# A change to a kernel

A Trainium2 kernel in raw Bass. Each change is traced through the code before it is run; then its result is given, and at the end why.

## The inputs

The reference program's inputs, by name, type and shape:

~~~text
L0_attn_a_x: float32 [8, 512, 128]
L0_attn_a_Wq: float32 [128, 128]
L0_attn_a_Wk: float32 [128, 128]
L0_attn_a_Wv: float32 [128, 128]
L0_attn_a_Wo: float32 [128, 128]
L0_attn_b_W_attn: float32 [384, 128]
L0_attn_b_W_out: float32 [128, 128]
L0_ffn_Ws: float32 [128, 8]
L0_ffn_bs: float32 [8]
L0_ffn_Wg: float32 [8, 128, 344]
L0_ffn_Wu: float32 [8, 128, 344]
L0_ffn_Wd: float32 [8, 344, 128]
L1_attn_a_Wk: float32 [128, 1024]
L1_attn_a_Wv: float32 [128, 1024]
L1_attn_a_Wq: float32 [128, 1024]
L1_attn_a_Wbeta: float32 [128, 16]
L1_attn_a_Wout: float32 [1024, 128]
L1_attn_b_Wq: float32 [128, 128]
L1_attn_b_Wk: float32 [128, 128]
L1_attn_b_Wv: float32 [128, 128]
L1_attn_b_Wp: float32 [128, 128]
L1_attn_b_bp: float32 [128]
L1_attn_b_rel_embed: float32 [256, 128]
L1_ffn_gate_w: float32 [8, 128]
L1_ffn_down_w: float32 [8, 64, 128]
L1_ffn_down_b: float32 [8, 64]
L1_ffn_up_w: float32 [8, 128, 64]
L1_ffn_up_b: float32 [8, 128]
~~~

## The kernel

This version passes the check below. Parts that the changes do not touch are left out, as marked.

~~~python
from contextlib import ExitStack
import concourse.bass as bass
from concourse import mybir
F32 = mybir.dt.float32
BF16 = mybir.dt.bfloat16
ACT = mybir.ActivationFunctionType
ALU = mybir.AluOpType
AX = mybir.AxisListType
P = 128
T = 512
NT = T // P
H = 16
HD = P // H
DM = 64
NC2 = H * DM // P
E = 8
EPS = 1e-5
MASKED = -1e30
Q_PART = [0, 1, 2, 0, 1, 0]
K_PART = [0, 0, 0, 1, 1, 2]
SLOTS = len(Q_PART)
KROWS = SLOTS * HD
G4 = 4
NG = H // G4
BLOCKS = [(0, 0), (0, 1), (0, 2), (0, 3), (1, 1), (1, 2), (1, 3), (3, 3), (2, 2), (2, 3)]
SLOT = {b: n for n, b in enumerate(BLOCKS)}
COLS = len(BLOCKS) * P
JOBS = [[0], [1, 3], [2]]
JOB_AT = [0, 512, 1024]
JOB_N = [512, 512, 256]
LAYERS = ["attn_a", "moe_1", "attn_b", "moe_2", "lin_attn", "adapter_1", "rel_attn", "adapter_2"]
def build(nc, a_x, a_wq, a_wk, a_wv, a_wo, b_wattn, b_wout, m_ws, m_bs, m_wg, m_wu, m_wd,
          l_wk, l_wv, l_wq, l_wbeta, l_wout, r_wq, r_wk, r_wv, r_wp, r_bp, r_rel,
          d_gate, d_dw, d_db, d_uw, d_ub, out):
    B = a_x.shape[0]
    F = m_wg.shape[2]
    FT = [(j * P, min(P, F - j * P)) for j in range((F + P - 1) // P)]
    NF = len(FT)
    BN = d_dw.shape[1]
    KD = E * BN // P
    assert (a_x.shape[1], a_x.shape[2]) == (T, P) and r_rel.shape[0] == 2 * P and 2 * BN == P
    with ExitStack() as ctx:
        def sb(name, shape, dt=F32):
            return ctx.enter_context(nc.sbuf_tensor(name, shape, dt))
        def sem(name):
            return ctx.enter_context(nc.semaphore(name))
# ... lines 47 to 52 left out
        half = sb("half", [P, 1])
        spread_q = sb("spread_q", [P, 3, H // 2, 2, 8, HD], BF16)
        spread_k = sb("spread_k", [P, 3, H // 2, 2, 8, HD], BF16)
        pick_max = sb("pick_max", [P, G4, P], BF16)
        head_of = sb("head_of", [P, H])
        pair_of = sb("pair_of", [P, 2])
        before = sb("before", [P, E, E])
# ... lines 60 to 89 left out
        WORK = 29800
        work = sb("work", [P, WORK])
        def part(at, shape, dt=F32):
# ... lines 93 to 105 left out
        NSTAGE = 3 + 1 + 4 + 2 + KD + KD
        stage, at = part(0, [NSTAGE, P])
        stage_gate, at = part(at, [P])
        q_st, at = part(0, [H // 2, T], BF16)
        k_st, at = part(at, [H // 2, T], BF16)
        ring_at = at
        res, at = part(ring_at, [2, T])
        k_parts, at = part(at, [3, T], BF16)
        q_parts, at = part(ring_at + 3072, [3, T + 2], BF16)
        qk_part = lambda w, n: (q_parts[:, n, 1:T + 1], k_parts[:, n, :])[w]
        prob, at = part(at, [2, COLS])
        neg_max, at = part(at, [2, NT, G4])
        max_res, at = part(at, [2, NT, G4])
        max_part, at = part(at, [2, NT, 4 * G4], BF16)
        rden, at = part(at, [2, NT, G4])
        IC = 16
        q_masked0, _ = part(ring_at, [2, IC, NT * H], BF16)
        q_masked1, at = part(ring_at + 2 * T + 3 * T // 2, [2, IC, NT * H], BF16)
# ... lines 124 to 127 left out
        sc, at = part(at2, [H, len(BLOCKS), P])
        r_neg_max, at = part(at, [2, NT])
        r_rden, at = part(at, [2, NT, G4])
        silu, at = part(0, [2, T])
        hidden, at = part(at, [2, NF, T])
        lg, at = part(at, [NT, E])
        gt, at = part(at, [NT, E, E])
        eq, at = part(at, [NT, E, E])
        rank, at = part(at, [NT, E])
        top, at = part(at, [NT])
        lgd, at = part(at, [NT, E])
        ex, at = part(at, [NT, E])
        mix, at = part(at, [NT, E])
        tot, at = part(at, [NT])
        l_qT, at = part(0, [NC2, T])
        l_kT, at = part(at, [NC2, T])
        l_k, at = part(at, [NT, H * DM])
        l_v, at = part(at, [NT, H * DM])
        l_vk, at = part(at, [NT, H * DM])
        l_sq, at = part(at, [2, T])
        l_sqk, at = part(at, [2, 512])
        l_wt, at = part(at, [2, 2, NT, P])
        l_st, at = part(at, [2, NT - 1, P])
        l_tmp, at = part(at, [2, NT, P])
        l_beta, at = part(at, [NT, H])
        l_ssum, at = part(at, [2, NT, H])
        l_rec, at = part(at, [2, NT, H])
        l_inv, at = part(at, [2, NT, H])
        pooled, at = part(0, [1])
        pool_rep, at = part(at, [P])
        d_hid, at = part(at, [KD, T])
        d_up, at = part(at, [KD, P])
        d_lg, at = part(at, [E])
        d_negm, at = part(at, [1])
        d_ex, at = part(at, [E])
        d_z, at = part(at, [1])
        d_gt, at = part(at, [E, E])
        d_eq, at = part(at, [E, E])
        d_rank, at = part(at, [E])
        d_w, at = part(at, [E])
        d_s, at = part(at, [1])
        d_w4, at = part(at, [KD])
        d_wT, at = part(at, [P])
        psum = ctx.enter_context(nc.psum_tensor("banks", [P, 8, 512], F32))
        def bank(n):
            return psum[:, n, :]
        loaded = sem("loaded")
        experts_in = sem("expert_weights_loaded")
# ... lines 176 to 184 left out
        x_free = sem("x_free")
        step = sem("vector_step")
        x_done = sem("layer_done")
        normed = sem("norm_stats")
# ... lines 189 to 194 left out
        a_res = sem("attn_part_rest")
        a_mid = sem("attn_part_mid")
        a_lo = sem("attn_part_lo")
        a_v = sem("attn_values")
        a_spread = sem("attn_spread")
        a_qst = sem("attn_q_stacked")
        a_kst = sem("attn_k_stacked")
        a_s1 = sem("attn_scores_rows")
        a_max = sem("attn_row_max")
        a_mparts = sem("attn_max_parts")
        a_maxT = sem("attn_max_transposed")
        a_mrow = sem("attn_max_rows")
        a_s2 = sem("attn_scores_columns")
# ... lines 208 to 284 left out
        CONSTS = 6 + 2 * SLOTS + 3 + 4
        ROW_JOBS = [(3, 2, 0), (2, 3, 0), (0, 3, 3 * P), (1, 4, 0)]
# ... lines 287 to 319 left out
            def turn(b, last):
                if not last:
                    sp.wait_ge(x_done, 2)
                    sp.dma_start(x_next[:, :, :], x_rows[b + 1]).then_inc(x_in, 16)
                sp.wait_ge(x_done, 16)
                sp.dma_start(out_rows[b], x[:, :, :]).then_inc(x_out, 16)
                sp.wait_ge(ended, 4)
                sp.sem_clear(turn_sems)
                sp.nop().then_inc(started, 1)
                sp.wait_ge(x_out, 16 * b + 16)
                if not last:
                    sp.nop().then_inc(x_free, 1)
# ... lines 332 to 334 left out
        def pool_norm(eng, n):
            for t in range(NT):
                eng.wait_ge(normed, 12 * n + (5, 8, 11, 12)[t])
                eng.tensor_tensor(rstd[:, t:t + 1], rstd[:, t:t + 1], half[:, 0:1],
                                  ALU.pow).then_inc(rstd_ok, 1)
        def mask_q(eng, c, n):
            src = q_parts[:, n, 0:T].rearrange("p (t i) -> p i t", t=NT)[:, IC * c:IC * c + IC, :]
            return eng.tensor_tensor(q_masked[c % 2][:, n, :, :].rearrange("p i (t h) -> p i t h", t=NT),
                                     src.unsqueeze(3).to_broadcast([P, IC, NT, H]),
                                     head_of[:, :].unsqueeze(1).unsqueeze(1).to_broadcast([P, IC, NT, H]),
                                     ALU.mult)
        def pool_rel(eng):
            def mask(c):
                if c % 2 == 0:
                    return
                if c == 1:
                    eng.wait_ge(r_shift, 1)
                    eng.wait_ge(a_lo, 6)
                else:
                    eng.wait_ge(r_rel_ok, 2 * (IC // 8) * (c - 1))
                mask_q(eng, c, 1).then_inc(r_qmp, 1)
# ... lines 356 to 438 left out
                pool_norm(eng, 5)
                pool_norm(eng, 6)
                pool_rel(eng)
                pool_norm(eng, 7)
                eng.nop().then_inc(ended, 1)
                eng.wait_ge(started, b + 1)
        def spread_bank(n, i):
            return (4 if n == 2 else 3) + i % 4
        def act_norm(eng, n):
            half_T = T // 2
            for i in range(2):
                eng.wait_ge(xn_T, 2 * n + i + 1)
                cols = slice(half_T * i, half_T * i + half_T)
                m = eng.activation(xnT[:, cols], bank(6 + i)[:, cols], ACT.Copy)
            m.then_inc(xnT_ok, 1)
        def act_parts(eng, n, scale):
            eng.wait_ge(a_proj, 3 * n + 1)
            eng.activation(qk_part(0, 0), bank(0), ACT.Copy, scale=scale).then_inc(a_hi, 1)
            eng.wait_ge(a_proj, 3 * n + 2)
            eng.activation(qk_part(1, 0), bank(1), ACT.Copy).then_inc(a_hi, 1)
            for w in range(2):
                eng.wait_ge(a_res, 2 * n + w + 1)
                eng.activation(qk_part(w, 1), res[:, w, :], ACT.Copy).then_inc(a_mid, 1)
        def act_stack(eng, n, g):
            eng.wait_ge(a_spread, H * n + 2 * g + 1)
            eng.activation(q_st[:, g, :], bank(spread_bank(n, 2 * g)), ACT.Copy).then_inc(a_qst, 1)
        def group_columns(eng, n, G, bk):
            eng.wait_ge(a_pv, H * n + G4 * (G + 1))
            if G >= 1:
                eng.wait_ge(a_rows, NG * n + G)
            eng.activation(xnT[:, :], bank(bk), ACT.Copy).then_inc(a_cols, 1)
        def act_attn(eng, n, scale):
            act_parts(eng, n, scale)
            for g in range(H // 2):
                act_stack(eng, n, g)
            def max_rows(G):
                eng.wait_ge(a_maxT, NG * n + G + 1)
                if G >= 2:
                    eng.wait_ge(a_s2, 3 * (H * n + G4 * (G - 1)))
                eng.activation(neg_maxT[0:3 * G4, G % 2, :], bank(6 + G % 2)[0:3 * G4, 0:T // 2].bitcast(BF16),
                               ACT.Copy).then_inc(a_mrow, 1)
            max_rows(0)
            for h in range(H):
                if h >= 2:
                    eng.wait_ge(a_pv, H * n + h - 1)
                for j in range(3):
                    if j == 0 and h % G4 == G4 - 1 and h < H - 1:
                        max_rows(h // G4 + 1)
                    eng.wait_ge(a_s2, 3 * (H * n + h) + j + 1)
                    eng.activation(prob[:, h % 2, JOB_AT[j]:JOB_AT[j] + JOB_N[j]],
                                   bank(3 + j)[:, 0:JOB_N[j]], ACT.Exp).then_inc(a_prob, 1)
                if h % G4 == 0 and h > 0:
                    group_columns(eng, n, h // G4 - 1, 6 + (h // G4 - 1) % 2)
            group_columns(eng, n, NG - 1, 6 + (NG - 1) % 2)
            eng.wait_ge(a_oT, n + 1)
            eng.activation(xnT[:, :], bank(0), ACT.Copy).then_inc(a_oTs, 1)
        def act_moe(eng, n):
            eng.wait_ge(m_lgd, n + 1)
            eng.activation(ex[:, :, :], lgd[:, :, :], ACT.Exp).then_inc(m_ex, 1)
            for i in range(E * NF):
                w = FT[i % NF][1]
                eng.wait_ge(m_g, E * NF * n + i + 1)
                if i >= 2:
                    eng.wait_ge(m_h, E * NF * n + i - 1)
                eng.activation(silu[0:w, i % 2, :], bank(i % 2)[0:w, :], ACT.Silu).then_inc(m_silu, 1)
        def act_lin(eng):
# ... lines 505 to 507 left out
            for i in range(2 * NC2):
                dst = (l_qT, l_kT)[i % 2][:, i // 2, :]
                eng.wait_ge(l_pq, i + 1)
                eng.activation(dst, bank(i % 2), ACT.Copy).then_inc(l_qk, 1)
                if i % 2 == 0:
                    eng.wait_ge(l_qk, i + 1)
# ... lines 514 to 518 left out
            def columns(c):
                eng.wait_ge(l_oT, c + 1)
                eng.activation(l_kT[:, c, :], bank(6 + c % 2), ACT.Copy).then_inc(l_oTs, 1)
            for c in range(NC2):
                eng.wait_ge(l_stp, c + 1)
                if c >= 2:
                    eng.wait_ge(l_o, c - 1)
                else:
                    eng.wait_ge(l_zero, 1)
                for r in range(2):
                    own = slice(DM * r, DM * r + DM)
                    i = eng.activation(l_st[own, c % 2, :, own],
                                       bank(2 + c % 2)[own, 0:(NT - 1) * P].rearrange("p (u d) -> p u d", d=P)[:, :, own],
                                       ACT.Copy)
                i.then_inc(l_sts, 1)
                if c >= 2:
# ... lines 535 to 537 left out
        def act_adapter(eng, n):
            eng.wait_ge(d_lgs, n + 1)
            eng.activation(d_ex[:, :], d_lg[:, :], ACT.Exp, bias=d_negm[:, 0:1],
                           accum_out=d_z[:, 0:1]).then_inc(d_exs, 1)
            for k in range(KD):
                eng.wait_ge(d_dn, KD * n + k + 1)
                eng.activation(d_hid[:, k, :], bank(k), ACT.Gelu, bias=down_b[:, k:k + 1]).then_inc(d_hs, 1)
            eng.wait_ge(d_wTp, n + 1)
            eng.activation(d_wT[0:E, :], bank(5)[0:E, 0:P], ACT.Copy).then_inc(d_wTs, 1)
        def act_rel(eng):
            act_parts(eng, 2, float(HD) ** -0.5)
            act_stack(eng, 2, 0)
            act_stack(eng, 2, 1)
            for i in range(P // 8):
                q8 = slice(8 * i, 8 * i + 8)
                eng.wait_ge(r_rel_ok, 2 * i + 2)
                v = bank((2 * i + 1) % 4).rearrange("p (i t h) -> p h t i", i=8, t=NT)
                eng.activation(sc[:, :, 1:10:4, q8], v[:, :, 1:4, :], ACT.Copy)
                eng.activation(sc[:, :, 3, q8], v[:, :, 3, :], ACT.Copy).then_inc(r_odd, 1)
                eng.wait_ge(r_even, i + 1)
                v = bank((2 * i) % 4).rearrange("p (i t h) -> p h t i", i=8, t=NT)
                eng.activation(sc[:, :, 2:7:4, q8], v[:, :, 2:4, :], ACT.Copy).then_inc(r_late, 1)
                if i % 2 == 0 and i // 2 + 2 < H // 2:
                    act_stack(eng, 2, i // 2 + 2)
            def exps(h):
                at = {0: 0, 1: P, 2: 3 * P, 3: 6 * P}
                if h >= 2:
                    eng.wait_ge(r_pT, 3 * (h - 1))
                for n, (t, bk, col) in enumerate(ROW_JOBS):
                    eng.wait_ge(r_max, 4 * h + (3 if n == 1 else n + 1))
                    eng.activation(r_prob[:, h % 2, at[t]:at[t] + (t + 1) * P],
                                   bank(bk)[:, col:col + (t + 1) * P], ACT.Exp,
                                   bias=r_neg_max[:, h % 2, t:t + 1]).then_inc(r_p, 1)
            def columns(h):
                for j in range(2):
                    eng.wait_ge(r_pT, 3 * h + j + 1)
                    if h >= 2:
                        eng.wait_ge(a_pv, 2 * H + h - 1)
                    eng.activation(r_probT[:, h % 2, JOB_AT[j]:JOB_AT[j] + JOB_N[j]],
                                   bank(5 + (3 * h + j) % 2)[:, 0:JOB_N[j]], ACT.Copy).then_inc(r_pTa, 1)
            for i in range(1, H + 3):
                if i - 3 >= G4 and (i - 3) % G4 == 0:
                    group_columns(eng, 2, (i - 3) // G4 - 1, 7)
                if 2 <= i <= H + 1:
                    columns(i - 2)
                if i <= H:
                    exps(i - 1)
            group_columns(eng, 2, NG - 1, 7)
            eng.wait_ge(a_oT, 3)
            eng.activation(xnT[:, :], bank(0), ACT.Copy).then_inc(a_oTs, 1)
        @block.scalar
        def _(eng):
# ... lines 590 to 609 left out
        def pe_norm(eng, n):
            for t in range(NT):
                eng.wait_ge(xn_ok, 4 * n + t + 1)
                m = eng.transpose(bank(6 + t // 2)[:, P * t:P * t + P], xn[:, t, :], ident[:, :])
                if t % 2 == 1:
                    m.then_inc(xn_T, 1)
        def pe_project(eng, n, w):
            eng.wait_ge(xnT_ok, (0, 2, 6)[n] + 1)
            eng.matmul(bank(0), w[:, 0, :], xnT[:, :], start=True, stop=True).then_inc(a_proj, 1)
            eng.matmul(bank(1), w[:, 1, :], xnT[:, :], start=True, stop=True).then_inc(a_proj, 1)
            for t in range(NT):
                m = eng.matmul(bank(2)[:, P * t:P * t + P], xnT[:, P * t:P * t + P], w[:, 2, :],
                               start=True, stop=True)
            m.then_inc(a_proj, 1)
        def pe_spread(eng, n, i):
            g, w2 = i // 2, i % 2
            if i >= 4:
                eng.wait_ge((a_qst, a_kst)[w2], H // 2 * n + g - 1)
            for x_part in range(3):
                if g == 0:
                    eng.wait_ge((a_hi, a_mid, a_lo)[x_part], 2 * n + w2 + 1)
                spread = (spread_q, spread_k)[w2][:, x_part, g].rearrange("p r s d -> p (r s d)")
                m = eng.matmul(bank(spread_bank(n, i)), spread, qk_part(w2, x_part),
                               start=(x_part == 0), stop=(x_part == 2))
            m.then_inc(a_spread, 1)
        def weigh_columns(eng, bk, h, p_cols):
            row = 32 * (h % G4)
            for s in range(NT):
                at = P * SLOT[(s, s)]
                m = eng.matmul(bank(bk)[row:row + HD + 1, P * s:T], values[:, s, h, :],
                               p_cols[:, h % 2, at:at + T - P * s], start=(s == 0), stop=(s == NT - 1))
            m.then_inc(a_pv, 1)
        def group_rows(eng, n, G, bk):
            eng.wait_ge(a_cols, NG * n + G + 1)
            for t in range(NT):
                m = eng.transpose(bank(bk)[:, P * t:P * t + P], xnT[:, P * t:P * t + P], ident[:, :])
            m.then_inc(a_rows, 1)
# ... lines 647 to 658 left out
                    m.then_inc(a_y, 1)
        def rows_of(G):
            return ([[(hh, 3, 0)] for hh in range(G4)] + [[(hh, 2, 0)] for hh in range(G4)] +
                    [[(r, t, 0), (r + 2, t, (t + 1) * P)] for t in (1, 0) for r in range(2)])
        NROW = len(rows_of(0))
        AHEAD = 7
        FIRST_ROWS = [range(2 * i, 2 * i + 2) for i in range(NROW // 2)]
        def stacked(st, h, cols):
            r = h % 2
            return st[64 * r:64 * r + KROWS, h // 2, cols]
        def pe_attn(eng, n, w):
            pe_project(eng, n, w)
            def score_rows(G, jobs):
                for i in jobs:
                    k = NROW * G + i
                    if k == 2:
                        eng.wait_ge(a_v, n + 1)
                    if k >= 3:
                        eng.wait_ge(a_max, NROW * NG * n + k - 2)
                    for hh, t, col in rows_of(G)[i]:
                        h, N = G4 * G + hh, (t + 1) * P
                        eng.wait_ge(a_qst, H // 2 * n + h // 2 + 1)
                        eng.wait_ge(a_kst, H // 2 * n + h // 2 + 1)
                        eng.matmul(bank(k % 3)[:, col:col + N], stacked(q_st, h, slice(P * t, P * t + P)),
                                   stacked(k_st, h, slice(0, N)), start=True, stop=False)
                        m = eng.matmul(bank(k % 3)[:, col + N - P:col + N], identb[:, :], mask_qk[:, :],
                                       start=False, stop=True)
                    m.then_inc(a_s1, 1)
            def max_columns(G):
                eng.wait_ge(a_mparts, NG * n + G + 1)
                if G >= 2:
                    eng.wait_ge(a_o, NG * n + G - 1)
                for t in range(NT):
                    m = eng.transpose(bank(6 + G % 2)[0:3 * G4, P // 2 * t:P // 2 * (t + 1)].bitcast(BF16),
                                      max_part[:, G % 2, t, 0:3 * G4], identb[:, :])
                m.then_inc(a_maxT, 1)
            def score_columns(h):
# ... lines 696 to 698 left out
                for j in range(3):
# ... lines 700 to 702 left out
                    for s in JOBS[j]:
                        N = T - P * s
                        eng.matmul(bank(3 + j)[:, col:col + N], stacked(k_st, h, slice(P * s, P * s + P)),
                                   stacked(q_st, h, slice(P * s, T)), start=True, stop=False)
                        eng.matmul(bank(3 + j)[:, col:col + P], identb[:, :], mask_kq[:, :],
                                   start=False, stop=False)
                        m = eng.matmul(bank(3 + j)[:, col:col + N], pick_max[:, hh, :],
                                       neg_maxT[:, G % 2, P * s:T], start=False, stop=True)
                        col += N
                    m.then_inc(a_s2, 1)
            def weigh(h):
                G, hh = h // G4, h % G4
                eng.wait_ge(a_prob, 3 * (H * n + h + 1))
                weigh_columns(eng, 6 + G % 2, h, prob)
            for g in range(H // 2):
                pe_spread(eng, n, 2 * g)
                pe_spread(eng, n, 2 * g + 1)
                if g >= 2:
                    score_rows(0, FIRST_ROWS[g - 2])
            score_rows(1, range(0, 3))
            max_columns(0)
            score_rows(1, range(3, AHEAD))
            for h in range(H):
                G = h // G4
                score_columns(h)
                if h % G4 == 0 and G + 1 < NG:
                    score_rows(G + 1, range(AHEAD, NROW))
                if h % G4 == 1 and G >= 1:
                    group_rows(eng, n, G - 1, 6 + (G - 1) % 2)
                if h % G4 >= 2 and G + 2 < NG:
                    score_rows(G + 2, (range(0, 3), range(3, AHEAD))[h % G4 - 2])
                if h % G4 == 2 and G + 1 < NG:
                    max_columns(G + 1)
                if h >= 1:
# ... lines 737 to 747 left out
            def down(e):
                eng.wait_ge(m_h, NF * (E * n + e + 1))
                if e >= 2:
                    eng.wait_ge(m_acc, E * n + e - 1)
                for t in range(NT):
                    for j, (_, w) in enumerate(FT):
                        m = eng.matmul(bank(4 + e % 2)[:, P * t:P * t + P],
                                       hidden[0:w, e % 2, j, P * t:P * t + P], wd[0:w, e, j, :],
                                       start=(j == 0), stop=(j == NF - 1))
                m.then_inc(m_y, 1)
# ... lines 758 to 778 left out
            def sum_squares(i):
                eng.wait_ge(l_sqr, i + 1)
                for t in range(NT):
                    at = H * t + 2 * i
                    m = eng.matmul(bank(5)[:, at:at + 2], l_sq[:, i % 2, P * t:P * t + P], pair_of[:, :],
                                   start=True, stop=True)
                m.then_inc(l_ss, 1)
# ... lines 786 to 797 left out
            def scores(c):
                for r in range(2):
                    h = 2 * c + r
                    if h >= 2:
                        eng.wait_ge(l_wts, h - 1)
                    else:
                        eng.wait_ge(l_qk, 2 * NC2)
                    for t in range(NT):
                        m = eng.matmul(bank(r)[:, P * t:P * t + P], l_kT[64 * r:64 * r + 64, c, P * t:P * t + P],
                                       l_qT[64 * r:64 * r + 64, c, P * t:P * t + P], start=True, stop=True)
                    m.then_inc(l_sc, 1)
            def states(c):
                eng.wait_ge(l_vks, c + 1)
                if c >= 2:
                    eng.wait_ge(l_sts, c - 1)
                else:
                    eng.wait_ge(l_kv, 2 * NC2)
                for u in range(NT - 1):
                    m = eng.matmul(bank(2 + c % 2)[:, P * u:P * u + P], l_k[:, u + 1, P * c:P * c + P],
                                   l_vk[:, u + 1, P * c:P * c + P], start=True, stop=True)
                m.then_inc(l_stp, 1)
# ... lines 819 to 835 left out
            def transposes(c):
                eng.wait_ge(l_os, c + 1)
                if c >= 2:
                    eng.wait_ge(l_oTs, c - 1)
                for t in range(NT):
                    m = eng.transpose(bank(6 + c % 2)[:, P * t:P * t + P], l_v[:, t, P * c:P * c + P], ident[:, :])
                m.then_inc(l_oT, 1)
# ... lines 843 to 875 left out
                if t % 2 == 1:
                    m.then_inc(d_y, 1)
        def pe_rel(eng, w):
            pe_project(eng, 2, w)
            eng.wait_ge(a_res, 6)
            eng.wait_ge(a_v, 3)
            for i in range(4):
                pe_spread(eng, 2, i)
            for i in range(P // 8):
                for par in range(2):
                    k = 2 * i + par
                    if i >= 2:
                        eng.wait_ge((r_even, r_odd)[par], i - 1)
                    if i >= 2 and par == 0:
                        eng.wait_ge(r_late, i - 1)
                    c = 8 * i // IC
# ... lines 892 to 895 left out
                        first = (P * par - q) % (2 * P)
                        for n, (rp, qp) in enumerate([(0, 0), (0, 1), (1, 0)]):
                            m = eng.matmul(bank(k % 4)[:, 64 * (q % 8):64 * (q % 8) + 64],
                                           relT[:, rp, first:first + P], q_masked[c % 2][:, qp, q % IC, :],
                                           start=(n == 0), stop=(n == 2))
                    m.then_inc(r_rel_ok, 1)
                if i + 4 < H:
                    pe_spread(eng, 2, i + 4)
            def qk(h, j):
                k = 3 * h + j
                if k >= 2:
                    eng.wait_ge(r_sum, k - 1)
                else:
                    eng.wait_ge(r_even, P // 8)
                    eng.wait_ge(r_late, P // 8)
                    eng.wait_ge(r_odd, P // 8)
                    eng.wait_ge(a_qst, 3 * H // 2)
                    eng.wait_ge(a_kst, 3 * H // 2)
                col = 0
                for s in JOBS[j]:
                    N = T - P * s
                    eng.matmul(bank(k % 2)[:, col:col + N], stacked(k_st, h, slice(P * s, P * s + P)),
                               stacked(q_st, h, slice(P * s, T)), start=True, stop=False)
                    m = eng.matmul(bank(k % 2)[:, col:col + P], identb[:, :], mask_kq[:, :],
                                   start=False, stop=True)
                    col += N
                m.then_inc(r_main, 1)
            def rows(h):
                eng.wait_ge(r_sum, 3 * (h + 1))
                for i, (t, bk, col) in enumerate(ROW_JOBS):
                    if h >= 1 and i != 2:
                        eng.wait_ge(r_p, 4 * (h - 1) + (1, 3, 3, 4)[i])
                    for s in range(t + 1):
                        m = eng.transpose(bank(bk)[:, col + P * s:col + P * s + P], sc[:, h, SLOT[(s, t)], :],
                                          ident[:, :])
                    if i != 1:
                        m.then_inc(r_sT, 1)
            def columns(h, j):
                at = {0: 0, 1: P, 2: 3 * P, 3: 6 * P}
                k = 3 * h + j
                if j == 0:
                    eng.wait_ge(r_p, 4 * (h + 1))
                    if h >= G4 + 2 and h % G4 == 2:
                        eng.wait_ge(a_o, 2 * NG + h // G4)
                if k >= 2:
                    h2, j2 = (k - 2) // 3, (k - 2) % 3
                    if j2 < 2:
                        eng.wait_ge(r_pTa, 2 * h2 + j2 + 1)
                    else:
                        eng.wait_ge(r_pTv, h2 + 1)
                first = JOB_AT[j] // P
# ... lines 947 to 951 left out
            def weigh(h):
                G, hh = h // G4, h % G4
                eng.wait_ge(r_pTa, 2 * h + 2)
                eng.wait_ge(r_pTv, h + 1)
                if hh == 0 and G >= 1:
                    eng.wait_ge(a_cols, 2 * NG + G)
                weigh_columns(eng, 7, h, r_probT)
# ... lines 959 to 1008 left out
        def _(eng):
            steps = [0]
            def link(ins):
                steps[0] += 1
                ins.then_inc(step, 1)
                eng.wait_ge(step, steps[0])
            def flat(n):
                return bank(n).rearrange("p (t d) -> p t d", t=NT)
# ... lines 1017 to 1040 left out
            def add_to_x(bk, done, n, src=x):
                def half(i):
                    eng.wait_ge(done, 2 * n + i + 1)
                    tiles = slice(2 * i, 2 * i + 2)
                    eng.tensor_tensor(x[:, tiles, :], src[:, tiles, :],
                                      bank(bk + i)[:, 0:2 * P].rearrange("p (t d) -> p t d", t=2),
                                      ALU.add).then_inc(x_done, 1)
                half(0)
                return lambda: half(1)
            def parts_of_qk(n, scale):
                for w in range(2):
                    eng.wait_ge(a_hi, 2 * n + w + 1)
                    eng.scalar_tensor_tensor(out=res[:, w, :], in0=bank(w), scalar=(scale, 1.0)[w],
                                             in1=qk_part(w, 0), op0=ALU.mult,
                                             op1=ALU.subtract).then_inc(a_res, 1)
                if n == 2:
                    eng.memset(q_parts[:, 0:2, 0:1], 0.0).then_inc(r_shift, 1)
                for w in range(2):
                    eng.wait_ge(a_res, 2 * n + w + 1)
                    eng.wait_ge(a_mid, 2 * n + w + 1)
                    eng.tensor_tensor(qk_part(w, 2), res[:, w, :], qk_part(w, 1),
                                      ALU.subtract).then_inc(a_lo, 1)
                eng.wait_ge(a_proj, 3 * n + 3)
                eng.tensor_copy(values[:, :, :, 0:HD], bank(2).rearrange("p (t h d) -> p t h d", t=NT, h=H))\
                   .then_inc(a_v, 1)
            def stack_k(n, g):
                eng.wait_ge(a_spread, H * n + 2 * g + 2)
                eng.tensor_copy(k_st[:, g, :], bank(spread_bank(n, 2 * g + 1))).then_inc(a_kst, 1)
            def heads_out(n, G, bk, inv):
                eng.wait_ge(a_rows, NG * n + G + 1)
                o = bank(bk).rearrange("p (t h d) -> p t h d", t=NT, h=G4)
                link(eng.reciprocal(inv[:, G % 2, :, :].unsqueeze(3), o[:, :, :, HD:HD + 1]))
                eng.tensor_tensor(
                    xn[:, :, HD * G4 * G:HD * G4 * (G + 1)].rearrange("p t (h d) -> p t h d", h=G4),
                    o[:, :, :, 0:HD], inv[:, G % 2, :, :].unsqueeze(3).to_broadcast([P, NT, G4, HD]),
                    ALU.mult).then_inc(a_o, 1)
            def attn(n, scale):
                parts_of_qk(n, scale)
                def row_max(G, jobs):
                    for i in jobs:
                        k = NROW * (NG * n + G) + i
                        eng.wait_ge(a_s1, k + 1)
                        job = rows_of(G)[i]
                        hh, t, _ = job[0]
                        src = bank((NROW * G + i) % 3)[:, 0:len(job) * (t + 1) * P]
                        src = src.rearrange("p (h k) -> p h k", h=len(job))
                        hs = slice(hh, hh + 2 * len(job) - 1, 2)
                        eng.tensor_reduce(neg_max[:, G % 2, t, hs], src, AX.X, ALU.max,
                                          negate=True).then_inc(a_max, 1)
                def split_max(G):
                    b = G % 2
                    eng.wait_ge(a_max, NROW * (NG * n + G + 1))
                    hi, mid, lo = (max_part[:, b, :, G4 * p:G4 * p + G4] for p in range(3))
                    link(eng.tensor_copy(hi, neg_max[:, b, :, :]))
                    link(eng.tensor_tensor(max_res[:, b, :, :], neg_max[:, b, :, :], hi, ALU.subtract))
                    link(eng.tensor_copy(mid, max_res[:, b, :, :]))
                    eng.tensor_tensor(lo, max_res[:, b, :, :], mid, ALU.subtract).then_inc(a_mparts, 1)
                for g in range(H // 2):
                    stack_k(n, g)
                    if g >= 2:
                        row_max(0, FIRST_ROWS[g - 2])
                split_max(0)
                row_max(1, range(AHEAD))
                for G in range(NG):
                    if G + 1 < NG:
                        row_max(G + 1, range(AHEAD, NROW))
                        split_max(G + 1)
                    if G >= 1:
                        heads_out(n, G - 1, 6 + (G - 1) % 2, rden)
                    if G + 2 < NG:
                        row_max(G + 2, range(AHEAD))
                heads_out(n, NG - 1, 6 + (NG - 1) % 2, rden)
                if n == 0:
                    eng.wait_ge(x_free, 1)
                return add_to_x(1, a_y, n, x if n else x_next)
            def moe(n):
                eng.wait_ge(m_logit, n + 1)
# ... lines 1118 to 1192 left out
                def scale_values(c):
                    src = l_v[:, :, P * c:P * c + P].rearrange("p t (r d) -> p t r d", r=2)
                    dst = l_vk[:, :, P * c:P * c + P].rearrange("p t (r d) -> p t r d", r=2)
                    eng.tensor_tensor(dst, src,
                                      l_inv[:, 1, :, 2 * c:2 * c + 2].unsqueeze(3).to_broadcast([P, NT, 2, DM]),
                                      ALU.mult).then_inc(l_vks, 1)
                def mask_scores(c):
                    for r in range(2):
                        h = 2 * c + r
                        eng.wait_ge(l_sc, h + 1)
                        if c >= 2:
                            eng.wait_ge(l_o, c - 1)
                        eng.tensor_tensor(l_wt[:, c % 2, r, :, :], flat(r),
                                          keep_ge[:, :].unsqueeze(1).to_broadcast([P, NT, P]),
                                          ALU.mult).then_inc(l_wts, 1)
                def sum_states(c):
                    eng.wait_ge(l_sts, c + 1)
                    s = [l_st[:, c % 2, u, :] for u in range(NT - 1)]
                    link(eng.tensor_tensor(s[1], s[1], s[2], ALU.add))
                    eng.tensor_tensor(s[0], s[0], s[1], ALU.add).then_inc(l_sums, 1)
                def scale_out(c):
                    eng.wait_ge(l_o, c + 1)
                    if c >= 2:
                        eng.wait_ge(l_os, c - 1)
                    o = bank(4 + c % 2).rearrange("p (t r d) -> p t r d", t=NT, r=2)
                    dst = l_tmp[:, c % 2, :, :].rearrange("p t (r d) -> p t r d", r=2)
                    eng.tensor_tensor(dst, o,
                                      l_inv[:, 0, :, 2 * c:2 * c + 2].unsqueeze(3).to_broadcast([P, NT, 2, DM]),
                                      ALU.mult).then_inc(l_ts, 1)
# ... lines 1222 to 1232 left out
            def adapter(n):
# ... lines 1234 to 1261 left out
                i.then_inc(d_ups, 1)
                return add_to_x(4, d_y, n)
            def rel():
                parts_of_qk(2, float(HD) ** -0.5)
                def mask(c):
                    if c == 0:
                        eng.wait_ge(r_shift, 1)
                        eng.wait_ge(a_lo, 6)
                    if c >= 2:
                        eng.wait_ge(r_rel_ok, 2 * (IC // 8) * (c - 1))
                    mask_q(eng, c, 0).then_inc(r_qm, 1)
                    if c % 2 == 0:
                        mask_q(eng, c, 1).then_inc(r_qm, 1)
                mask(0)
                stack_k(2, 0)
                mask(1)
                stack_k(2, 1)
                for i in range(P // 8):
                    eng.wait_ge(r_rel_ok, 2 * i + 1)
                    v = bank((2 * i) % 4).rearrange("p (i t h) -> p h t i", i=8, t=NT)
                    q8 = slice(8 * i, 8 * i + 8)
                    eng.tensor_copy(sc[:, :, 0:9:4, q8], v[:, :, 0:3, :])
                    eng.tensor_copy(sc[:, :, 7, q8], v[:, :, 3, :]).then_inc(r_even, 1)
                    if i % 2 == 1:
                        if i // 2 + 2 < P // IC:
                            mask(i // 2 + 2)
                            stack_k(2, i // 2 + 2)
                eng.wait_ge(r_late, P // 8)
                eng.wait_ge(r_odd, P // 8)
                eng.wait_ge(r_even, P // 8)
                eng.wait_ge(r_diag, 4 * (P // IC))
                def add(h, j):
                    k = 3 * h + j
                    eng.wait_ge(r_main, k + 1)
                    b = JOB_AT[j] // P
                    v = sc[:, h, b:b + JOB_N[j] // P, :].rearrange("p b i -> p (b i)")
                    eng.tensor_tensor(v, v, bank(k % 2)[:, 0:JOB_N[j]], ALU.add).then_inc(r_sum, 1)
                def row_max(h):
                    for i, (t, bk, col) in enumerate(ROW_JOBS):
                        eng.wait_ge(r_sT, 3 * h + (1, 2, 2, 3)[i])
                        eng.tensor_reduce(r_neg_max[:, h % 2, t:t + 1], bank(bk)[:, col:col + (t + 1) * P], AX.X,
                                          ALU.max, negate=True).then_inc(r_max, 1)
                def column(h):
                    eng.wait_ge(r_pT, 3 * h + 3)
                    if h >= 2:
                        eng.wait_ge(a_pv, 2 * H + h - 1)
                    eng.tensor_copy(r_probT[:, h % 2, JOB_AT[2]:JOB_AT[2] + JOB_N[2]],
                                    bank(5 + (3 * h + 2) % 2)[:, 0:JOB_N[2]]).then_inc(r_pTv, 1)
                for i in range(H + 2):
# ... lines 1311 to 1313 left out
                    if 1 <= i <= H:
                        row_max(i - 1)
                    if i < H:
                        add(i, 2)
# ... lines 1318 to 1368 left out
_INS = ['L0_attn_a_x', 'L0_attn_a_Wq', 'L0_attn_a_Wk', 'L0_attn_a_Wv', 'L0_attn_a_Wo', 'L0_attn_b_W_attn',
# ... lines 1370 to 1373 left out
def kernel(**inputs):
# ... lines 1375 to 1380 left out
    for name in _INS:
        a = _np.ascontiguousarray(inputs[name])
        arrays[f"in_{name}_dram"] = a
        args.append(nc.dram_tensor(f"in_{name}_dram", a.shape, _mybir.dt.from_np(a.dtype), kind="ExternalInput").ap())
    shape = arrays["in_L0_attn_a_x_dram"].shape
    args.append(nc.dram_tensor("out_0_dram", shape, _mybir.dt.float32, kind="ExternalOutput").ap())
# ... lines 1387 to 1390 left out
~~~

## The check

Each version is built for the chip and then run in the instruction-level simulator with its race detector on. The run must end, and the outputs must be finite and agree with the reference within bounds. A version can fail by a data race, a semaphore race, a deadlock, NaN or inf, wrong values, a read of memory that it has not written, or a refusal by the build. The simulator fills memory that was never written with NaN and refuses most reads of bytes that still belong to an earlier tile.

## Change 1, to the kernel above

~~~diff
--- before.py
+++ after.py
@@ -20,6 +20,7 @@
 K_PART = [0, 0, 0, 1, 1, 2]
 SLOTS = len(Q_PART)
 KROWS = SLOTS * HD
+PAIRS = [0, 2, 1, 3, 4, 6, 5, 7]
 G4 = 4
 NG = H // G4
 BLOCKS = [(0, 0), (0, 1), (0, 2), (0, 3), (1, 1), (1, 2), (1, 3), (3, 3), (2, 2), (2, 3)]
@@ -198,7 +199,8 @@
         a_v = sem("attn_values")
         a_spread = sem("attn_spread")
         a_qst = sem("attn_q_stacked")
-        a_kst = sem("attn_k_stacked")
+        a_kst = sem("attn_k_stacked_vec")
+        a_ksa = sem("attn_k_stacked_act")
         a_s1 = sem("attn_scores_rows")
         a_max = sem("attn_row_max")
         a_mparts = sem("attn_max_parts")
@@ -442,6 +444,15 @@
                 pool_norm(eng, 7)
                 eng.nop().then_inc(ended, 1)
                 eng.wait_ge(started, b + 1)
+        def spread_job(w, at):
+            return 4 * (at // 2) + 2 * w + at % 2
+        def wait_stacked(eng, n, w, at):
+            if w == 0:
+                eng.wait_ge(a_qst, H // 2 * n + at + 1)
+            elif n == 2 or at < 2:
+                eng.wait_ge(a_kst, 2 * n + at + 1)
+            else:
+                eng.wait_ge(a_ksa, (H // 2 - 2) * n + at - 1)
         def spread_bank(n, i):
             return (4 if n == 2 else 3) + i % 4
         def act_norm(eng, n):
@@ -459,9 +470,11 @@
             for w in range(2):
                 eng.wait_ge(a_res, 2 * n + w + 1)
                 eng.activation(qk_part(w, 1), res[:, w, :], ACT.Copy).then_inc(a_mid, 1)
-        def act_stack(eng, n, g):
-            eng.wait_ge(a_spread, H * n + 2 * g + 1)
-            eng.activation(q_st[:, g, :], bank(spread_bank(n, 2 * g)), ACT.Copy).then_inc(a_qst, 1)
+        def act_stack(eng, n, w, at):
+            i = spread_job(w, at)
+            eng.wait_ge(a_spread, H * n + i + 1)
+            eng.activation((q_st, k_st)[w][:, PAIRS[at], :], bank(spread_bank(n, i)),
+                           ACT.Copy).then_inc((a_qst, a_ksa)[w], 1)
         def group_columns(eng, n, G, bk):
             eng.wait_ge(a_pv, H * n + G4 * (G + 1))
             if G >= 1:
@@ -469,8 +482,12 @@
             eng.activation(xnT[:, :], bank(bk), ACT.Copy).then_inc(a_cols, 1)
         def act_attn(eng, n, scale):
             act_parts(eng, n, scale)
-            for g in range(H // 2):
-                act_stack(eng, n, g)
+            for at in range(0, H // 2, 2):
+                act_stack(eng, n, 0, at)
+                act_stack(eng, n, 0, at + 1)
+                if at >= 2:
+                    act_stack(eng, n, 1, at)
+                    act_stack(eng, n, 1, at + 1)
             def max_rows(G):
                 eng.wait_ge(a_maxT, NG * n + G + 1)
                 if G >= 2:
@@ -546,8 +563,8 @@
             eng.activation(d_wT[0:E, :], bank(5)[0:E, 0:P], ACT.Copy).then_inc(d_wTs, 1)
         def act_rel(eng):
             act_parts(eng, 2, float(HD) ** -0.5)
-            act_stack(eng, 2, 0)
-            act_stack(eng, 2, 1)
+            act_stack(eng, 2, 0, 0)
+            act_stack(eng, 2, 0, 1)
             for i in range(P // 8):
                 q8 = slice(8 * i, 8 * i + 8)
                 eng.wait_ge(r_rel_ok, 2 * i + 2)
@@ -557,8 +574,9 @@
                 eng.wait_ge(r_even, i + 1)
                 v = bank((2 * i) % 4).rearrange("p (i t h) -> p h t i", i=8, t=NT)
                 eng.activation(sc[:, :, 2:7:4, q8], v[:, :, 2:4, :], ACT.Copy).then_inc(r_late, 1)
-                if i % 2 == 0 and i // 2 + 2 < H // 2:
-                    act_stack(eng, 2, i // 2 + 2)
+                if i % 4 == 2 and (i + 2) // 2 < H // 2:
+                    act_stack(eng, 2, 0, (i + 2) // 2)
+                    act_stack(eng, 2, 0, (i + 2) // 2 + 1)
             def exps(h):
                 at = {0: 0, 1: P, 2: 3 * P, 3: 6 * P}
                 if h >= 2:
@@ -621,17 +639,22 @@
                 m = eng.matmul(bank(2)[:, P * t:P * t + P], xnT[:, P * t:P * t + P], w[:, 2, :],
                                start=True, stop=True)
             m.then_inc(a_proj, 1)
-        def pe_spread(eng, n, i):
-            g, w2 = i // 2, i % 2
-            if i >= 4:
-                eng.wait_ge((a_qst, a_kst)[w2], H // 2 * n + g - 1)
+        def pe_spread(eng, n, step):
+            w2 = step % 2
+            places = [2 * (step // 2), 2 * (step // 2) + 1]
+            if step >= 2:
+                wait_stacked(eng, n, w2, places[1] - 2)
             for x_part in range(3):
-                if g == 0:
+                if step < 2:
                     eng.wait_ge((a_hi, a_mid, a_lo)[x_part], 2 * n + w2 + 1)
-                spread = (spread_q, spread_k)[w2][:, x_part, g].rearrange("p r s d -> p (r s d)")
-                m = eng.matmul(bank(spread_bank(n, i)), spread, qk_part(w2, x_part),
-                               start=(x_part == 0), stop=(x_part == 2))
-            m.then_inc(a_spread, 1)
+                for at in places:
+                    g = PAIRS[at]
+                    rows = slice(32 * (g // 2), 32 * (g // 2) + 32)
+                    spread = (spread_q, spread_k)[w2][rows, x_part, g].rearrange("p r s d -> p (r s d)")
+                    m = eng.matmul(bank(spread_bank(n, spread_job(w2, at))), spread,
+                                   qk_part(w2, x_part)[rows, :], start=(x_part == 0), stop=(x_part == 2))
+                    if x_part == 2:
+                        m.then_inc(a_spread, 1)
         def weigh_columns(eng, bk, h, p_cols):
             row = 32 * (h % G4)
             for s in range(NT):
@@ -662,7 +685,6 @@
                     [[(r, t, 0), (r + 2, t, (t + 1) * P)] for t in (1, 0) for r in range(2)])
         NROW = len(rows_of(0))
         AHEAD = 7
-        FIRST_ROWS = [range(2 * i, 2 * i + 2) for i in range(NROW // 2)]
         def stacked(st, h, cols):
             r = h % 2
             return st[64 * r:64 * r + KROWS, h // 2, cols]
@@ -677,8 +699,8 @@
                         eng.wait_ge(a_max, NROW * NG * n + k - 2)
                     for hh, t, col in rows_of(G)[i]:
                         h, N = G4 * G + hh, (t + 1) * P
-                        eng.wait_ge(a_qst, H // 2 * n + h // 2 + 1)
-                        eng.wait_ge(a_kst, H // 2 * n + h // 2 + 1)
+                        for w2 in range(2):
+                            wait_stacked(eng, n, w2, PAIRS.index(h // 2))
                         eng.matmul(bank(k % 3)[:, col:col + N], stacked(q_st, h, slice(P * t, P * t + P)),
                                    stacked(k_st, h, slice(0, N)), start=True, stop=False)
                         m = eng.matmul(bank(k % 3)[:, col + N - P:col + N], identb[:, :], mask_qk[:, :],
@@ -714,11 +736,10 @@
                 G, hh = h // G4, h % G4
                 eng.wait_ge(a_prob, 3 * (H * n + h + 1))
                 weigh_columns(eng, 6 + G % 2, h, prob)
-            for g in range(H // 2):
-                pe_spread(eng, n, 2 * g)
-                pe_spread(eng, n, 2 * g + 1)
-                if g >= 2:
-                    score_rows(0, FIRST_ROWS[g - 2])
+            for step in range(H // 2):
+                pe_spread(eng, n, step)
+                if step >= 4:
+                    score_rows(0, range(3 * (step - 4), 3 * (step - 3)))
             score_rows(1, range(0, 3))
             max_columns(0)
             score_rows(1, range(3, AHEAD))
@@ -879,8 +900,8 @@
             pe_project(eng, 2, w)
             eng.wait_ge(a_res, 6)
             eng.wait_ge(a_v, 3)
-            for i in range(4):
-                pe_spread(eng, 2, i)
+            pe_spread(eng, 2, 0)
+            pe_spread(eng, 2, 1)
             for i in range(P // 8):
                 for par in range(2):
                     k = 2 * i + par
@@ -899,8 +920,8 @@
                                            relT[:, rp, first:first + P], q_masked[c % 2][:, qp, q % IC, :],
                                            start=(n == 0), stop=(n == 2))
                     m.then_inc(r_rel_ok, 1)
-                if i + 4 < H:
-                    pe_spread(eng, 2, i + 4)
+                if i % 2 == 1 and i // 2 + 2 < H // 2:
+                    pe_spread(eng, 2, i // 2 + 2)
             def qk(h, j):
                 k = 3 * h + j
                 if k >= 2:
@@ -909,8 +930,8 @@
                     eng.wait_ge(r_even, P // 8)
                     eng.wait_ge(r_late, P // 8)
                     eng.wait_ge(r_odd, P // 8)
-                    eng.wait_ge(a_qst, 3 * H // 2)
-                    eng.wait_ge(a_kst, 3 * H // 2)
+                    wait_stacked(eng, 2, 0, H // 2 - 1)
+                    wait_stacked(eng, 2, 1, H // 2 - 1)
                 col = 0
                 for s in JOBS[j]:
                     N = T - P * s
@@ -1063,9 +1084,10 @@
                 eng.wait_ge(a_proj, 3 * n + 3)
                 eng.tensor_copy(values[:, :, :, 0:HD], bank(2).rearrange("p (t h d) -> p t h d", t=NT, h=H))\
                    .then_inc(a_v, 1)
-            def stack_k(n, g):
-                eng.wait_ge(a_spread, H * n + 2 * g + 2)
-                eng.tensor_copy(k_st[:, g, :], bank(spread_bank(n, 2 * g + 1))).then_inc(a_kst, 1)
+            def stack_k(n, at):
+                i = spread_job(1, at)
+                eng.wait_ge(a_spread, H * n + i + 1)
+                eng.tensor_copy(k_st[:, PAIRS[at], :], bank(spread_bank(n, i))).then_inc(a_kst, 1)
             def heads_out(n, G, bk, inv):
                 eng.wait_ge(a_rows, NG * n + G + 1)
                 o = bank(bk).rearrange("p (t h d) -> p t h d", t=NT, h=G4)
@@ -1095,10 +1117,9 @@
                     link(eng.tensor_tensor(max_res[:, b, :, :], neg_max[:, b, :, :], hi, ALU.subtract))
                     link(eng.tensor_copy(mid, max_res[:, b, :, :]))
                     eng.tensor_tensor(lo, max_res[:, b, :, :], mid, ALU.subtract).then_inc(a_mparts, 1)
-                for g in range(H // 2):
-                    stack_k(n, g)
-                    if g >= 2:
-                        row_max(0, FIRST_ROWS[g - 2])
+                stack_k(n, 0)
+                stack_k(n, 1)
+                row_max(0, range(NROW))
                 split_max(0)
                 row_max(1, range(AHEAD))
                 for G in range(NG):
@@ -1285,7 +1306,9 @@
                     if i % 2 == 1:
                         if i // 2 + 2 < P // IC:
                             mask(i // 2 + 2)
-                            stack_k(2, i // 2 + 2)
+                    if i % 4 == 3 and (i + 1) // 2 < H // 2:
+                        stack_k(2, (i + 1) // 2)
+                        stack_k(2, (i + 1) // 2 + 1)
                 eng.wait_ge(r_late, P // 8)
                 eng.wait_ge(r_odd, P // 8)
                 eng.wait_ge(r_even, P // 8)
~~~

### Trace

1. The hunks, in the diff's order.
 - `PAIRS = [0, 2, 1, 3, 4, 6, 5, 7]` maps a place to a head pair.
 - `a_kst` gets a new name string, and a new semaphore `a_ksa` is added.
 - `spread_job` and `wait_stacked` are new helpers over `a_qst`, `a_kst` and `a_ksa`.
 - `act_stack` takes `w, at` and may now write `k_st` from ScalarE.
 - `act_attn` stacks all of q, and k at places 2 to 7.
 - `act_rel` stacks two q places when `i % 4 == 2`.
 - `pe_spread` does two places per step, each contracting 32 rows, into banks 3..6 (n=0,1) or 4..7 (n=2).
 - `FIRST_ROWS` is removed; `score_rows` waits through `wait_stacked`; its jobs for G=0 go three per step from step 4.
 - `pe_rel` calls steps 0 and 1, then steps 2..7 on odd `i`; `qk` uses `wait_stacked`.
 - VectorE `stack_k` takes a place. `attn` keeps only places 0 and 1, then `row_max(0, range(NROW))`. `rel` stacks two places when `i % 4 == 3`.

2. Job numbers. `4 * (at // 2) + 2 * w + at % 2`: step 0 (w=0, places 0,1) gives jobs 0,1; step 3 (w=1, places 2,3) gives 6,7; step 7 gives 14,15. Each step gives 2·step and 2·step+1, in the order of the two `m.then_inc(a_spread, 1)`. Eight steps give 16 = H per layer, so `H * n + i + 1` names the right matmul. TensorE matmuls complete in program order by the Trainium skill's TensorE page, so the count is sound.

3. Do 32 rows hold all the data? HD = 8, so pair g uses rows 16g..16g+15, and `32 * (g // 2)` gives the block containing them. g=2 uses 32..47 in block 32..63; g=7 uses 112..127 in block 96..127. Both operands start at 0/32/64/96, legal row tiles. The contents of `spread_q` are left out, but a head's own rows are in the slice.

4. Do two row tiles write one bank at once? In a step the pair is (0,2), (1,3), (4,6) or (5,7), whose blocks differ, and the jobs differ by one, so the banks differ: step 0 writes 3 and 4, step 1 writes 5 and 6. Each bank sees one row tile over its three `x_part` matmuls. Reuse comes two steps later, behind `wait_stacked(eng, n, w2, places[1] - 2)`.

5. Those reuse waits, for n=0. Step 2 waits `a_qst >= 2`; step 3 `a_kst >= 2`; step 4 `a_qst >= 4`; step 5 `a_ksa >= 2` (place 3: 6·0+3-1); step 6 `a_qst >= 6`; step 7 `a_ksa >= 4`. ScalarE order is q0 q1, q2 q3 k2 k3, q4 q5 k4 k5, q6 q7 k6 k7. k2 needs step 3, which needs VectorE's two stacks, which need only step 1. No cycle. For n=1 the bases are 8, 2 and 6, matching 8 + 2 + 6 increments per layer. Each semaphore has one incrementing engine.

6. Rel layer, n=2. `a_kst` starts at 4 and reaches 12; `wait_stacked(eng, 2, 1, 7)` asks 4+8=12. `a_qst` reaches 24 and is asked for 24. PE steps 2..7 come after i = 1,3,5,7,9,11. ScalarE stacks at i=2 (step 2), 6 (step 4), 10 (step 6); VectorE at i=3 (step 3), 7 (step 5), 11 (step 7). Step 7 waits `a_kst >= 10`, given by VectorE at i=7. Every producer precedes its consumer, so there is no deadlock here.

7. Operand waits in `score_rows`. G=0 heads 0..3 have pairs 0,0,1,1, so places 0 and 2: `a_qst >= 8n+3`, `a_kst >= 2n+1`, `a_ksa >= 6n+1`. G=1 has pairs 2 and 3, so places 1 and 3, with at most `a_ksa >= 6n+2`. Both are issued by step 3, before the first call at step 4. Jobs 0..2, 3..5, 6..8, 9..11 cover NROW = 12. Job 3 waits for `a_max` 1, which VectorE gives after its two stacks. No cycle. Banks 0..2 are freed by the `a_lo` waits of steps 0 and 1 and by `a_v` at k=2.

8. Who frees the last use of each spread bank? The last jobs are 12 (q6, bank 3), 13 (q7, bank 4), 14 (k6, bank 5) and 15 (k7, 3 + 15 % 4 = bank 6). All four are now read by ScalarE in `act_attn`. No later `pe_spread` of that layer waits for them: step 7 stops at `a_ksa >= 6n+4`, which is k5.

9. The next PE writer of bank 6 is `max_columns(0)`, called after `score_rows(1, range(0, 3))`: `eng.transpose(bank(6 + G % 2)[0:3 * G4, ...]...)` with G=0, partitions 0..11, columns 0..255. Its only wait is `eng.wait_ge(a_mparts, NG * n + G + 1)`; the other is for `G >= 2`. Does `a_mparts` imply that k7 was read? VectorE raises it in `split_max(0)`, after `row_max(0, ...)`, whose waits are `a_s1` from PE. In `attn` VectorE waits nothing from ScalarE after the parts.

10. Before this change `stack_k(n, 7)` read bank 6 on VectorE ahead of `split_max(0)`, so `a_mparts` covered it. The move to ScalarE removed that cover. Could another PE wait give it? `score_rows(0)` and `score_rows(1, 0..2)` wait for places 0, 2, 1 and 3, at most `a_ksa >= 6n+2`; their `a_max` waits come from VectorE; step 7 gives 6n+4. k7 needs 6n+6. All PE lines from `pe_spread` to `max_columns(0)` are printed, and none asks for it.

11. The accesses meet: ScalarE's `eng.activation(k_st[:, 7, :], bank(6), ...)` reads all 128 partitions and 512 columns; the transposes write rows 0..11 of that bank. They touch the same bytes in the same bank and quadrant, with nothing ordering the read before the write, in n=0 and n=1. The PSUM page of the Trainium skill calls such a pair on one bank and quadrant at one time a collision and says the chip does not arbitrate.

12. Banks 3, 4 and 5 are next written by `score_columns(0)`. Its opening waits are left out, so they are not judged; `max_rows(0)`, after all the stacking on ScalarE, could cover them through `a_mrow`. Whether `turn_sems` includes `a_ksa` is also left out.

13. Weighing: shapes, counts, row tiles and rel scheduling close. The fault met first is step 9: ScalarE's read of bank 6 for place 7 against the PE transpose of `max_columns(0)`, already in the first attention layer. Timing might let ScalarE finish early, but the code contains no ordering edge, so a data race report is the expected result.

Verdict before the run: it fails with a data race (chance of passing: 7 in 100).

### Result

The version failed with a data race.

~~~text
PsumBankConflict: PSUM bank conflict (core 0): PE WRITE(banks) and the earlier Activation READ(banks) both use PSUM bank 6, partitions 0-31, and nothing orders them: the earlier instruction is Activation instruction #20 and engine PE is only synchronized with Activation instructions through #16.
Prior Instruction I-441 : ACT Activation wait:S[attn_spread]>=16 out=[dt.bfloat16@work_set+7680:[[59600, 128], [1, 512]]] in=[dt.float32@banks_set+3072:[[4096, 128], [1, 512]], 0, 1, 0] func=ActivationFunctionType.Copy  update:S[attn_k_stacked_act]++1
Current Instruction I-1597 :  PE Matmult wait:S[attn_max_parts]>=1 out=[dt.bfloat16@banks_set+6144:[[8192, 12], [1, 128]]] in=[dt.bfloat16@identb_set:[[128, 128], [1, 128]], dt.bfloat16@work_set+21126:[[59600, 128], [1, 12]]] start_tensor_calc=True stop_tensor_calc=True is_transpose=True tile_size=(128, 32) tile_position=(0, 0) 
~~~

## Trying a fix

Step 9 found this. Activation instruction #20 is the read of bank 6 for k place 7 (`attn_spread` >= 16); I-1597 is `max_columns(0)`, waiting only on `attn_max_parts` >= 1. The synchronized #16 is k place 5, step 7's wait. PE needs `a_ksa >= 6n+6` there.

~~~diff
--- before.py
+++ after.py
@@ -708,4 +708,6 @@
                     m.then_inc(a_s1, 1)
             def max_columns(G):
+                if G == 0:
+                    wait_stacked(eng, n, 1, H // 2 - 1)
                 eng.wait_ge(a_mparts, NG * n + G + 1)
                 if G >= 2:
~~~

`wait_stacked(eng, n, 1, 7)` asks `a_ksa` for 6 and 12, the full counts of the two layers. ScalarE reaches them from spread steps that PE has already issued, so no cycle arises. ScalarE runs in order, so the wait also covers the last reads of banks 3, 4 and 5 before `score_columns(0)`. The remaining risk is a second fault that this one hid, likely in left-out lines such as `turn_sems`. Chance of passing: 85 in 100.

The patched version passed the check.

The pass shows that with this edge in place the check meets no fault; the patched version was not run on a chip. The patch cures the fault: `wait_stacked(eng, n, 1, H // 2 - 1)` waits for the very copy that reads bank 6. It gives up only a start, before that copy ends, of those transposes and of the PE work queued behind them, and keeps the change whole. The forecast's word on `turn_sems` was a guess at left-out lines. The printed lines show no other place to mend.

## Why change 1 failed

The deciding rule is the PSUM page's: two engines on one bank and quadrant must be ordered. Before the change, VectorE's program order put `stack_k(n, 7)` ahead of `split_max(0)`, so `a_mparts` proved the read done. `G == 0` suffices, since `G = 1` and `G = 3` use bank 7, which spreads of n = 0 and 1 avoid, and `G = 2` comes behind this wait on PE. On a chip a read that collides mostly returns wrong data; how often these two would overlap there was not measured.

The trace in hindsight. Steps 8 to 10 decided the case, and they hold: they named the bank, the place, the lone wait and the lost VectorE cover.

Step 12 left the waits of `score_columns` and the contents of `turn_sems` open; the patched version passed, so neither breaks the check there. The wait it adds also covers the last reads of banks 3, 4 and 5, so the pass does not show whether the left-out waits alone would. Step 3 rested on `spread_q` contents that are left out, and step 6 called the rel layer free of deadlock though part of `pe_rel` is unseen; the same pass supports both. That n = 1 has the same race, as step 11 says, follows from the code but is not shown by the failing run, which stopped at n = 0.

To carry over. When a PSUM access moves to another engine, find the next access by a different engine to that bank and quadrant, a read included, and check that the waits ahead of it still prove the moved access finished, especially where the old engine's later semaphore proved it only through its own program order.
